# A change to a kernel

A Trainium2 kernel in raw Bass. Each change is traced through the code before it is run; then its result is given, and at the end why.

## The inputs

From the reference program:

~~~python
kernel_name = 'mk_adj_preln_d2_adj_r2_d3e357'
~~~

The reference program's inputs, by name, type and shape:

~~~text
x: float32 [128, 64, 256]
adj: int32 [128, 64, 64]
L0_gnn_attn_w: float32 [3, 512]
L0_gnn_attn_b: float32 [3]
L0_gnn_W1: float32 [3, 256, 1024]
L0_gnn_b1: float32 [3, 1024]
L0_gnn_W2: float32 [3, 1024, 256]
L0_gnn_b2: float32 [3, 256]
L0_gnn_g1: float32 [3, 256]
L0_gnn_beta1: float32 [3, 256]
L0_gnn_g2: float32 [3, 256]
L0_gnn_beta2: float32 [3, 256]
L1_gnn_weights: float32 [2, 256, 256]
L1_gnn_bias: float32 [16, 256]
~~~

## The kernel

This version passes the check below. Parts that the changes do not touch are left out, as marked.

~~~python
from contextlib import ExitStack
import concourse.bass as bass
from concourse import mybir
F32 = mybir.dt.float32
F16 = mybir.dt.float16
I32 = mybir.dt.int32
ALU = mybir.AluOpType
ACT = mybir.ActivationFunctionType
AX_X = mybir.AxisListType.X
P = 128
N = 64
D = 256
K = D // P
F = 4 * D
C = F // P
L = 3
LABELS = 16
R = 4
# ... lines 19 to 21 left out
RING = 4
# ... lines 23 to 25 left out
SA = 16.0
SP = 256.0
SW = 64.0
SL = 16.0
FFN_LAG = 3
class Unit:
    def __init__(self, B, j, units):
        self.B, self.j, self.units = B, j, units
        self.fixed = isinstance(B, int)
        self.p = j // TEAM % L
    def there(self):
        return not self.fixed or 0 <= self.B * TURN + self.j < self.units
    def group(self):
        return self.B * TEAM + (self.j // TURN * TEAM + self.j % TEAM)
    def turns_of_two(self):
        return self.B * (TEAM // 2) + ((self.j // TURN * TEAM + self.j % TEAM) // 2 + 1)
    def ends(self):
        return self.p == L - 1 and self.there()
    def starts(self):
        return self.p == 0 and self.there()
    def done(self, each, n=0):
        if not self.fixed:
            return self.B * (TURN * each) + (self.j * each + n)
        k = self.B * TURN + self.j
        return min(max(k, 0), self.units) * each + (n if self.there() else 0)
def gnn_block(nc, x, adj, adjt_g, attn_w, attn_b, w1, b1, w2, b2, g1, g1_row, beta1, beta1_row, g2, beta2, wl, lab, out):
# ... lines 52 to 56 left out
    with ctx:
        def sb(name, shape, dt=F32):
            return ctx.enter_context(nc.sbuf_tensor(name, shape, dt))
        def psum(name, shape, dt=F32):
            return ctx.enter_context(nc.psum_tensor(name, shape, dt))
        def sem(name):
            return ctx.enter_context(nc.semaphore(name))
        w1_hi = sb("w1_hi", [P, L, K, F], F16)
        w1_lo = sb("w1_lo", [P, L, K, F], F16)
        w2_hi = sb("w2_hi", [P, L, C, D], F16)
        w2_lo = sb("w2_lo", [P, L, C, D], F16)
        wl_hi = sb("wl_hi", [P, K, D], F16)
# ... lines 69 to 75 stand in the diff
        c1_r = sb("c1_r", [P, L, D])
        b2_r = sb("b2_r", [P, L, D])
        g2_r = sb("g2_r", [P, L, D])
        beta2_r = sb("beta2_r", [P, L, D])
        attn_r = sb("attn_r", [P, L, 2, D])
        attn_b_r = sb("attn_b_r", [P, L])
        g1_c = sb("g1_c", [P, L, K])
        g1_s = sb("g1_s", [P, L, K])
        beta1_c = sb("beta1_c", [P, L, K])
        b1_c = sb("b1_c", [P, L, C])
        b1_f = sb("b1_f", [P, L, C])
        ident = sb("ident", [P, P], F16)
        blocks = sb("blocks", [P, P])
        delta = sb("delta", [P, N])
        wl_eye = sb("wl_eye", [P, K, D])
        labels = sb("labels", [P, LABELS // 2])
# ... lines 92 to 98 stand in the diff
        off = [sb(f"off{i}", [P, R, N]) for i in range(TEAM)]
        xs = [sb(f"xs{i}", [P, R, D]) for i in range(3)]
        x_hi = sb("x_hi", [P, R, D], F16)
# ... lines 102 to 104 left out
        diag = sb("diag", [P, R, N])
        score = sb("score", [P, R, N])
        leaky = sb("leaky", [P, R, N])
        row_max = sb("row_max", [P, R])
        shifted = sb("shifted", [P, R, N])
        expd = sb("expd", [P, R, N])
        row_sum = sb("row_sum", [P, R])
        row_sum_s = sb("row_sum_s", [P, R])
        inv_sum = sb("inv_sum", [P, 2, R])
        p_hi = sb("p_hi", [P, R, P], F16)
        p_lo = sb("p_lo", [P, R, P], F16)
# ... lines 116 to 126 left out
        xn = y
# ... lines 128 to 133 left out
        shift = sb("shift", [P, 4, R])
        x2 = [sb(f"x2_{i}", [P, R, D]) for i in range(2)]
        r_hi = sb("r_hi", [P, R, D], F16)
# ... lines 137 to 155 stand in the diff
        adj_loaded = sem("adj_loaded")
        x_again_loaded = sem("x_again_loaded")
        adjt_loaded = sem("adjt_loaded")
        stored = sem("stored")
        masks = sem("masks")
        halves_set = sem("halves_set")
        c1_ready = sem("c1_ready")
        rows_scaled = sem("rows_scaled")
        g1s_ready = sem("g1s_ready")
        w1_hi_ready = sem("w1_hi_ready")
        w1_lo_ready = sem("w1_lo_ready")
        w2_hi_ready = sem("w2_hi_ready")
        w2_lo_ready = sem("w2_lo_ready")
        b1_summed = sem("b1_summed")
        b1_ready = sem("b1_ready")
# ... lines 171 to 178 left out
        in_ready = sem("in_ready")
# ... lines 180 to 188 left out
        exp_ready = sem("exp_ready")
        sum_ready = sem("sum_ready")
        sum_scaled = sem("sum_scaled")
        inv_ready = sem("inv_ready")
        p_hi_ready = sem("p_hi_ready")
        p_lo_ready = sem("p_lo_ready")
        p_turned = sem("p_turned")
# ... lines 196 to 221 left out
        xn_ready = sem("xn_ready")
        xg_ready = sem("xg_ready")
        x_ready = sem("x_ready")
        x_again_ready = sem("x_again_ready")
# ... lines 226 to 229 left out
        last_norm = sem("last_norm")
        r_hi_ready = sem("r_hi_ready")
        r_lo_ready = sem("r_lo_ready")
        r_turned = sem("r_turned")
        rt_ready = sem("rt_ready")
        adjt_h_ready = sem("adjt_h_ready")
        onehot_ready = sem("onehot_ready")
        counted = sem("counted")
        counts_ready = sem("counts_ready")
# ... lines 239 to 248 stand in the diff
            with eng.Fori(1, G // TEAM - 1) as B:
                for j in range(TURN):
                    body(B, j)
# ... lines 252 to 255 left out
        block = ctx.enter_context(nc.Block())
        def wait(eng, semaphore, value):
            if not isinstance(value, int) or value > 0:
# ... lines 259 to 275 stand in the diff
                sp.wait_ge(w2_lo_ready, L)
                sp.dma_start(stage2[:, 0:2 * K, :], wl).then_inc(stage2_in, 16)
                sp.dma_start(lab_f[:, :], lab).then_inc(lab_in, 16)
            def body(B, j):
                coming, e, v, a3 = (Unit(B, j + i, U) for i in (4, 3, -1, -3))
                if j == -BEFORE:
                    sp.dma_start(x_in[e.j % 2][:, :, :], x_g[0]).then_inc(x_loaded[e.j % 2], 16)
                if coming.starts():
                    n = coming.group()
                    wait(sp, in_ready, (n - 1) * R)
                    sp.dma_start(x_in[coming.j % 2][:, :, :], x_g[n]).then_inc(x_loaded[coming.j % 2], 16)
                if e.starts():
# ... lines 288 to 302 stand in the diff
                        sp.dma_start(adjt_in[s * N:(s + 1) * N, :], adjt_g[n]).then_inc(adjt_loaded, 16)
                if a3.ends():
                    g = a3.group()
                    sp.wait_ge(result_ready, g * 2 + 2)
                    sp.dma_start(out_g[g], result[:, :, :]).then_inc(stored, 16)
            program(sp, body)
            sp.wait_ge(stored, 16 * G)
        @block.gpsimd
        def _(pool):
# ... lines 312 to 320 left out
            nc.gpsimd.memset(p_hi[:, :, :], 0.0)
            nc.gpsimd.memset(p_lo[:, :, :], 0.0).then_inc(masks, 1)
            pool.wait_ge(masks, 1)
            mark(delta[:, :], [[-1, N]], 0).then_inc(masks, 1)
            pool.wait_ge(masks, 2)
            mark(delta[:, :], [[-1, N]], -N).then_inc(masks, 1)
# ... lines 327 to 339 stand in the diff
                nc.gpsimd.tensor_tensor(shift[:, ln, :], neg_mean[:, ln, :], rstd[:, ln, :], ALU.mult).then_inc(done, 1)
            def body(B, j):
                a2, v, now, w, e = (Unit(B, j + i, U) for i in (-2, -1, 0, 1, 3))
                if e.starts():
                    n = e.group()
                    pool.wait_ge(in_var, n * 2 + 2)
                    wait(pool, in_ready, n * R)
                    scale_and_shift(LN_IN, in_rstd, n * 2 + 1)
                if w.there():
# ... lines 349 to 354 stand in the diff
                    nc.gpsimd.tensor_tensor(x_again[:, :, :], x_again[:, :, :], rows_of(beta2_r, L - 1), ALU.add).then_inc(x_again_ready, 1)
                if w.there():
                    pool.wait_ge(u_var, w.done(2, 2))
# ... lines 358 to 360 left out
                    nc.gpsimd.tensor_tensor(hb[w.j % 2][:, :, :], h[:, :, :], rows_of(g1_r, w.p), ALU.mult).then_inc(hg_ready, 1)
                if v.there():
                    pool.wait_ge(y_var, v.done(2, 2))
                    scale_and_shift(LN_Y, y_rstd, v.done(2, 1))
                if w.there():
                    pool.wait_ge(hg_ready, w.done(1, 1))
                    nc.gpsimd.tensor_tensor(hb[w.j % 2][:, :, :], hb[w.j % 2][:, :, :], rows_of(c1_r, w.p), ALU.add).then_inc(hb_ready, 1)
                if a2.ends():
                    g = a2.group()
# ... lines 370 to 396 stand in the diff
                act.wait_ge(wl_steps, 2)
                nc.scalar.activation(wl_hi[:, :, :], wl_eye[:, :, :], ACT.Copy, scale=SL).then_inc(wl_hi_ready, 1)
                act.wait_ge(lab_in, 16)
# ... lines 400 to 409 stand in the diff
                            act.wait_ge(b1_ready, now.p + 1)
                        act.wait_ge(hidden, now.done(C, c + 1))
                        wait(act, act_lo_ready, now.done(C, c + 1 - RING))
                        nc.scalar.activation(act32[:, c % RING, :], ps_h[c % 2][:, :], ACT.Gelu, bias=b1_f[:, now.p, c:c + 1],
                                             scale=1.0 / (SA * SW)).then_inc(act_ready, 1)
                        act.wait_ge(act_ready, now.done(C, c + 1))
                        wait(act, second, now.done(2 * C, 2 * (c + 1 - RING)))
                        nc.scalar.activation(act_hi[:, c % RING, :], act32[:, c % RING, :], ACT.Copy, scale=SA).then_inc(act_hi_ready, 1)
                    if c == 0 and a3.ends():
                        g = a3.group()
                        act.wait_ge(counted, g + 1)
                        nc.scalar.activation(counts[:, :], ps_counts, ACT.Copy, scale=SL).then_inc(counts_ready, 1)
                    if c == 0 and w.there():
                        act.wait_ge(p_turned, w.done(1, 1))
                        wait(act, mixed, w.done(2))
                        nc.scalar.activation(pt[:, :, :, :].rearrange("p s r i -> p (s r i)"), ps_t[:, :],
                                             ACT.Copy).then_inc(pt_ready, 1)
                    if c == 1 and a3.ends():
                        g = a3.group()
                        act.wait_ge(r_turned, g * 2 + 1)
                        nc.scalar.activation(rt[:, 0, :, :], ps_s[:, :, :], ACT.Copy).then_inc(rt_ready, 1)
# ... lines 431 to 441 stand in the diff
                        act.wait_ge(u_rstd, w.done(2, 2))
                        for r in range(R):
                            nc.scalar.activation(h[:, r, :], u[:, r, :], ACT.Identity, bias=shift[:, LN_U, r:r + 1],
                                                 scale=rstd[:, LN_U, r:r + 1]).then_inc(h_ready, 1)
                    if c == 4 and s.there():
                        act.wait_ge(shift_ready, s.done(1, 1))
                        wait(act, p_lo_ready, s.done(2))
                        nc.scalar.activation(expd[:, :, :], shifted[:, :, :], ACT.Exp).then_inc(exp_ready, 1)
                    if c == 5 and v.there():
# ... lines 451 to 460 left out
                    if c in (1, 2) and e.starts():
                        n = e.group()
                        act.wait_ge(in_rstd, n * 2 + 2)
                        wait(act, u_ready, upto(now, R))
                        for r in HALVES[c - 1]:
                            nc.scalar.activation(xs[j % 3][:, r, :], x_in[e.j % 2][:, r, :], ACT.Relu, bias=shift[:, LN_IN, r:r + 1],
                                                 scale=rstd[:, LN_IN, r:r + 1]).then_inc(in_ready, 1)
                    if c == 7 and a2.ends():
                        g = a2.group()
                        act.wait_ge(last_rstd, g * 2 + 2)
                        wait(act, r_lo_ready, g)
# ... lines 472 to 477 stand in the diff
            dve.wait_ge(masks, 1)
            for s in range(2):
                rows = slice(s * N, (s + 1) * N)
                nc.vector.memset(blocks[rows, rows], 1.0)
                for l in range(LABELS // 2):
                    label = l + s * (LABELS // 2)
# ... lines 484 to 499 stand in the diff
                for s in range(2):
                    wait(dve, wl_steps, s)
                    nc.vector.tensor_tensor(wl_eye[:, :, :], wl_eye[:, :, :], both[:, :, s, :], ALU.add).then_inc(wl_steps, 1)
                dve.wait_ge(wl_hi_ready, 2)
                nc.vector.scalar_tensor_tensor(out=wl_lo[:, :, :], in0=wl_eye[:, :, :], scalar=SL, in1=wl_hi[:, :, :],
                                               op0=ALU.mult, op1=ALU.subtract).then_inc(wl_ready, 1)
                nc.vector.scalar_tensor_tensor(out=lab_lo[:, :], in0=lab_f[:, :], scalar=SL, in1=lab_hi[:, :],
                                               op0=ALU.mult, op1=ALU.subtract).then_inc(wl_ready, 1)
# ... lines 508 to 510 left out
            def aggregate(ln, mv_done, mv_value, var_done, eps=EPS, scale=1.0):
                for r in range(R):
                    nc.vector.bn_aggr(mv[:, ln, r, :], stats[:, ln, r, :]).then_inc(mv_done, 1)
                dve.wait_ge(mv_done, mv_value)
                nc.vector.tensor_scalar(var[:, ln, :], mv[:, ln, :, 1], eps, scale, ALU.add, ALU.mult).then_inc(var_done, 1)
# ... lines 516 to 539 stand in the diff
                                nc.vector.tensor_tensor_reduce(dots_junk[:, i, :], xs[s.j % 3][:, r, :], attn_r[:, s.p, i, :], 1.0 / SA,
                                                               attn_b_r[:, s.p:s.p + 1] if i == 0 else 0.0, ALU.mult, ALU.add,
                                                               s_ij[:, s.j % 2, i, r:r + 1]).then_inc(dots_ready, 1)
                    if c == 1 and s.there():
                        dve.wait_ge(dots_ready, s.done(2 * R, 2 * R))
# ... lines 545 to 557 stand in the diff
                        dve.wait_ge(inv_ready, w.done(1, 1))
                        for r in range(R):
                            if r % 2 == 0:
                                dve.wait_ge(mixed, w.done(2, r // 2 + 1))
                            nc.vector.scalar_tensor_tensor(out=u[:, r, :], in0=ps_a[r // 2][:, r % 2, :],
                                                           scalar=inv_sum[:, w.j % 2, r:r + 1], in1=xs[w.j % 3][:, r, :],
                                                           op0=ALU.mult, op1=ALU.add).then_inc(u_ready, 1)
                        dve.wait_ge(u_ready, w.done(R, R))
                        statistics(LN_U, u, u_stats)
# ... lines 567 to 573 stand in the diff
                                                           in1=hb[v.j % 2][:, 2 * i:2 * i + 2, :], op0=ALU.mult,
                                                           op1=ALU.add).then_inc(y_ready, 1)
                    if c == 3 and s.there():
                        dve.wait_ge(spread, s.done(1, 1))
                        dve.wait_ge(off_ready, s.group() + 1)
                        for r in range(R):
                            nc.vector.scalar_tensor_tensor(out=score[:, r, :], in0=ps_s32[:, r * N:(r + 1) * N],
                                                           scalar=s_ij[:, s.j % 2, 0, r:r + 1], in1=off[s.j % TEAM][:, r, :],
                                                           op0=ALU.add, op1=ALU.add).then_inc(scored, 1)
# ... lines 583 to 593 left out
                    if c == 4 and w.there():
                        dve.wait_ge(h_ready, w.done(R, R))
                        wait(dve, h_turned, w.done(2))
                        nc.vector.tensor_scalar(h_hi[:, :, :], h[:, :, :], SA, None, ALU.mult).then_inc(h_hi_ready, 1)
                        dve.wait_ge(h_hi_ready, w.done(1, 1))
                        nc.vector.scalar_tensor_tensor(out=h_lo[:, :, :], in0=h[:, :, :], scalar=SA, in1=h_hi[:, :, :],
                                                       op0=ALU.mult, op1=ALU.subtract).then_inc(h_lo_ready, 1)
                    if c == 5 and e.starts():
                        n = e.group()
                        dve.wait_ge(adj_loaded, n * 16 + 16)
                        nc.vector.tensor_tensor(adj_f[:, :, :], adj_in[:, :, :], delta[:, :].unsqueeze(1).to_broadcast([P, R, N]),
                                                ALU.add).then_inc(adj_f_ready, 1)
                        dve.wait_ge(adj_f_ready, n + 1)
# ... lines 607 to 613 stand in the diff
                        wait(dve, stored, g * 16)
                        i = c - 5
                        dve.wait_ge(mapped, g * 2 + i + 1)
# ... lines 617 to 649 stand in the diff
                        n = coming.group()
                        dve.wait_ge(x_loaded[coming.j % 2], coming.turns_of_two() * 16)
                        wait(dve, in_rstd, n * 2)
# ... lines 653 to 657 left out
                    if last_step:
                        dve.wait_ge(last_stats, a2.group() * R + R)
                    if entry_step:
                        dve.wait_ge(in_stats, coming.group() * R + R)
                    of, chunk = (v, C - 1) if c == 0 else (now, c - 1)
                    if of.there():
                        dve.wait_ge(act_hi_ready, of.done(C, chunk + 1))
                        nc.vector.scalar_tensor_tensor(out=act_lo[:, chunk % RING, :], in0=act32[:, chunk % RING, :], scalar=SA,
                                                       in1=act_hi[:, chunk % RING, :], op0=ALU.mult,
                                                       op1=ALU.subtract).then_inc(act_lo_ready, 1)
                    if tail_step:
                        aggregate(LN_Y, y_mv, v.done(R, R), y_var)
                    if mix_step:
                        aggregate(LN_U, u_mv, w.done(R, R), u_var, eps=EPS * SA ** 2)
                    if last_step:
# ... lines 673 to 688 stand in the diff
                for k in range(K):
                    for n, (a, b) in enumerate(((w1_hi, 0), (w1_hi, 1), (w1_lo, 0))):
                        mm = nc.tensor.matmul(ps_h[c % 2][:, :], a[:, v.p, k, c * P:(c + 1) * P], ht[v.j % 2][:, b, k, :],
                                              start=(k == 0 and n == 0), stop=(k == K - 1 and n == 2))
                mm.then_inc(hidden, 1)
            def second_product(v, c):
                pe.wait_ge(act_lo_ready, v.done(C, c + 1))
                for r in range(R):
                    if c == 0 and r % 2 == 0:
                        wait(pe, y_ready, v.done(2, r // 2 - 1))
                    for n, (a, b) in enumerate(((act_hi, w2_hi), (act_hi, w2_lo), (act_lo, w2_hi))):
                        mm = nc.tensor.matmul(ps_f[r // 2][:, r % 2, :], a[:, c % RING, r * P:(r + 1) * P], b[:, v.p, c, :],
                                              start=(c == 0 and r % 2 == 0 and n == 0), stop=(c == C - 1 and n == 2),
                                              skip_group_check=True)
                    if r % 2:
                        mm.then_inc(second, 1)
            def turn(to_hi, hi, to_lo, lo, done):
                for to, of in ((to_hi, hi), (to_lo, lo)):
                    for r in range(R):
                        for k in range(K):
                            mm = nc.tensor.transpose(to[:, k, r * P:(r + 1) * P], of[:, r, k * P:(k + 1) * P], ident[:, :])
                    mm.then_inc(done, 1)
            ps_t_k = ps_t[:, :].rearrange("p (k r) -> p k r", k=K)
            pe.wait_ge(masks, MASK_STEPS)
# ... lines 713 to 727 stand in the diff
                    if c == 0 and w.there():
                        pe.wait_ge(p_lo_ready, w.done(2, 2))
                        wait(pe, ht_ready, upto(now, 2))
                        for i, of in enumerate((p_hi, p_lo)):
                            for r in range(R):
                                mm = nc.tensor.transpose(ps_t[:, (i * R + r) * P:(i * R + r + 1) * P], of[:, r, :], ident[:, :])
                        mm.then_inc(p_turned, 1)
                    if c == 1 and a3.ends():
                        g = a3.group()
                        pe.wait_ge(r_lo_ready, g + 1)
                        wait(pe, ht_ready, upto(now, 2))
                        wait(pe, pt_ready, upto(w, 1))
                        turn(ps_s, r_hi, ps_t_k, r_lo, r_turned)
                    if c == 1 and w.there():
# ... lines 742 to 749 left out
                        for r in range(R):
                            for n, (a, b) in enumerate(((0, x_hi), (0, x_lo), (1, x_hi))):
                                mm = nc.tensor.matmul(ps_a[r // 2][:, r % 2, :], pt[:, a, r, :], b[:, r, :],
# ... lines 753 to 762 left out
                    if c in (3, 4) and a3.ends():
# ... lines 764 to 768 left out
                        for r in HALVES[c - 3]:
                            tile = slice(r * P, (r + 1) * P)
                            for n, (a, b) in enumerate(((0, wl_hi), (0, wl_lo), (1, wl_hi))):
                                for k in range(K):
# ... lines 773 to 775 left out
                            mm = nc.tensor.matmul(ps_a[r // 2][:, r % 2, :], counts[:, tile], lab_lo[:, :], start=False, stop=True)
                            if r % 2:
                                mm.then_inc(mapped, 1)
                    if c == 6 and w.there():
                        pe.wait_ge(h_lo_ready, w.done(1, 1))
                        wait(pe, scored, upto(s, R))
                        wait(pe, pt_ready, upto(w, 1))
# ... lines 783 to 788 stand in the diff
                            pe.wait_ge(result_ready, g * 2 - 1)
                        pe.wait_ge(onehot_ready, g * 2 + 2)
                        wait(pe, u_ready, upto(w, R))
                        for l in range(LABELS // 2):
                            mm = nc.tensor.matmul(ps_counts, pick[:, l, :], onehot[:, l, :],
                                                  start=(l == 0), stop=(l == LABELS // 2 - 1))
                        mm.then_inc(counted, 1)
                    if c < FFN_LAG and v.there():
                        second_product(v, c + C - FFN_LAG)
                    if c >= FFN_LAG and now.there():
                        second_product(now, c - FFN_LAG)
            program(pe, body)
def kernel(x, adj, L0_gnn_attn_w, L0_gnn_attn_b, L0_gnn_W1, L0_gnn_b1, L0_gnn_W2, L0_gnn_b2, L0_gnn_g1, L0_gnn_beta1,
# ... lines 802 to 810 left out
    def row(a):
# ... lines 812 to 838 left out
~~~

## The check

Each version is built for the chip and then run in the instruction-level simulator with its race detector on. The run must end, and the outputs must be finite and agree with the reference within bounds. A version can fail by a data race, a semaphore race, a deadlock, NaN or inf, wrong values, a read of memory that it has not written, or a refusal by the build. The simulator fills memory that was never written with NaN and refuses most reads of bytes that still belong to an earlier tile. The race detector takes semaphore waits and drains, with what follows from them, as order. Queue order serves between TensorE's matmuls and transposes, except in the row-tile case below; on another engine it does not order a compute instruction's write after an earlier compute instruction's read, whatever the distance. It also counts as data races, when nothing orders them, two engines on one PSUM bank and 32-partition quadrant, reads included; two matmuls from different row tiles of one tiling mode into one bank and quadrant; and two Pool instructions in which different Q7 cores both read or both write the same 16 partitions, the cores being counted from each operand's start partition. A wait on an engine's compute instruction covers its earlier compute instructions. Most reads of SBUF or PSUM bytes last written under another tensor's name are refused, padding included.

## Change 1, to the kernel above

~~~diff
--- before.py
+++ after.py
@@ -69,7 +69,7 @@
         wl_lo = sb("wl_lo", [P, K, D], F16)
         lab_hi = sb("lab_hi", [LABELS, D], F16)
         lab_lo = sb("lab_lo", [LABELS, D], F16)
-        stage1 = sb("stage1", [P, K, F])
+        stage1 = [sb(f"stage1_{i}", [P, K, F]) for i in range(2)]
         stage2 = sb("stage2", [P, C, D])
         lab_f = sb("lab_f", [LABELS, D])
         g1_r = sb("g1_r", [P, L, D])
@@ -92,7 +92,6 @@
         pick = sb("pick", [P, LABELS // 2, LABELS], F16)
         half = sb("half", [P, R])
         x_in = [sb(f"x_in{i}", [P, R, D]) for i in range(2)]
-        x_again = sb("x_again", [P, R, D])
         adj_in = sb("adj_in", [P, R, N], I32)
         adjt_in = sb("adjt_in", [P, ROWS], I32)
         adj_f = sb("adj_f", [P, R, N])
@@ -137,19 +136,23 @@
         r_lo = sb("r_lo", [P, R, D], F16)
         rt = sb("rt", [P, 2, K, ROWS], F16)
         adjt_h = sb("adjt_h", [P, ROWS], F16)
+        x_again = stage1[1][:, 0, :].rearrange("p (r d) -> p r d", r=R)
         onehot = stage2[:, :, :].bitcast(F16).rearrange("p l (s d) -> p (l s d)", s=2).rearrange("p (l r) -> p l r", r=ROWS)
         counts = sb("counts", [LABELS, ROWS], F16)
-        last_n = stage1[:, 0, :].rearrange("p (r d) -> p r d", r=R)
-        result = stage1[:, 1, :].rearrange("p (r d) -> p r d", r=R)
+        last_n = stage1[0][:, 0, :].rearrange("p (r d) -> p r d", r=R)
+        result = stage1[0][:, 1, :].rearrange("p (r d) -> p r d", r=R)
         ps_h = [psum(f"ps_h{i}", [P, ROWS]) for i in range(2)]
         ps_f = [psum(f"ps_f{i}", [P, 2, D]) for i in range(2)]
         ps_a = [psum(f"ps_a{i}", [P, 2, D]) for i in range(2)]
         ps_s = psum("ps_s", [P, K, ROWS], F16)
         ps_t = psum("ps_t", [P, 2 * ROWS], F16)
         ps_s32 = ps_s[:, :, :].rearrange("p k r -> p (k r)").bitcast(F32)
+        ps_b1 = (ps_f[0][:, 0, :], ps_f[1][:, 0, :], ps_h[1][:, :])
         ps_counts = ps_a[0][0:LABELS, :, :].rearrange("p s d -> p (s d)")
-        consts_in = sem("consts_in")
-        stage1_in = sem("stage1_in")
+        columns_in = sem("columns_in")
+        attn_in = sem("attn_in")
+        rows_in = sem("rows_in")
+        stage1_in = [sem(f"stage1_in{i}") for i in range(2)]
         stage2_in = sem("stage2_in")
         lab_in = sem("lab_in")
         x_loaded = [sem(f"x_loaded{i}") for i in range(2)]
@@ -239,10 +242,10 @@
         mapped = sem("mapped")
         result_ready = sem("result_ready")
         MASK_STEPS = 6
-        CONSTS = 10
         HALVES = (range(0, R // 2), range(R // 2, R))
         U = G * L
         BEFORE, AFTER = 3, 3
+        W1_SLOTS, W2_SLOTS, LAST_MAP_SLOT = {0: 1, 2: 2}, {1: 1, 3: 2}, 5
         def program(eng, body):
             for j in range(-BEFORE, TURN):
                 body(0, j)
@@ -259,17 +262,21 @@
                 eng.wait_ge(semaphore, value)
         @block.sync
         def _(sp):
-            def load_constants():
+            def load_columns():
                 for tile, row in ((g1_c, g1), (beta1_c, beta1), (b1_c, b1)):
-                    sp.dma_start(tile[:, :, :], row).then_inc(consts_in, 16)
-                sp.dma_start(attn_r[:, :, :, :].rearrange("p l s d -> p (l s d)"), attn_w.to_broadcast([P, L * 2 * D])).then_inc(consts_in, 16)
-                sp.dma_start(attn_b_r[:, :], attn_b.to_broadcast([P, L])).then_inc(consts_in, 16)
+                    sp.dma_start(tile[:, :, :], row).then_inc(columns_in, 16)
+            def load_attention():
+                sp.dma_start(attn_r[:, :, :, :].rearrange("p l s d -> p (l s d)"), attn_w.to_broadcast([P, L * 2 * D])).then_inc(attn_in, 16)
+                sp.dma_start(attn_b_r[:, :], attn_b.to_broadcast([P, L])).then_inc(attn_in, 16)
+            def load_rows():
                 for tile, row in ((g1_r, g1_row), (c1_r, beta1_row), (b2_r, b2), (g2_r, g2), (beta2_r, beta2)):
-                    sp.dma_start(tile[:, :, :].rearrange("p l d -> p (l d)"), row.to_broadcast([P, L * D])).then_inc(consts_in, 16)
-            def load_layer(l):
-                wait(sp, w1_lo_ready, K * l)
-                wait(sp, b1_summed, l)
-                sp.dma_start(stage1[:, :, :], w1[l].rearrange("(k p) f -> p k f", p=P)).then_inc(stage1_in, 16)
+                    sp.dma_start(tile[:, :, :].rearrange("p l d -> p (l d)"), row.to_broadcast([P, L * D])).then_inc(rows_in, 16)
+            def load_w1(l):
+                if l >= 2:
+                    sp.wait_ge(w1_lo_ready, K * (l - 1))
+                    sp.wait_ge(b1_summed, l - 1)
+                sp.dma_start(stage1[l % 2][:, :, :], w1[l].rearrange("(k p) f -> p k f", p=P)).then_inc(stage1_in[l % 2], 16)
+            def load_w2(l):
                 wait(sp, w2_lo_ready, l)
                 sp.dma_start(stage2[:, :, :], w2[l].rearrange("(c p) d -> p c d", p=P)).then_inc(stage2_in, 16)
             def load_last_map():
@@ -288,15 +295,22 @@
                     n = e.group()
                     wait(sp, adj_f_ready, n)
                     sp.dma_start(adj_in[:, :, :], adj_g[n]).then_inc(adj_loaded, 16)
-                if j == -BEFORE:
-                    load_constants()
-                if j < 0:
-                    load_layer(j + BEFORE)
-                if e.fixed and B == 0 and j == 0:
+                if j == -3:
+                    load_columns()
+                    load_attention()
+                    load_w1(0)
+                    load_w2(0)
+                    load_w1(1)
+                    load_rows()
+                if j == -2:
+                    load_w1(2)
+                if e.fixed and B == 0 and j in W2_SLOTS:
+                    load_w2(W2_SLOTS[j])
+                if e.fixed and B == 0 and j == LAST_MAP_SLOT:
                     load_last_map()
                 if v.ends():
                     n = v.group()
-                    wait(sp, x_ready, Unit(B, j - 2, U).done(1, 1))
+                    wait(sp, x_ready, Unit(B, j - 2, U).done(2, 2))
                     sp.dma_start(x_again[:, :, :], x_g[n]).then_inc(x_again_loaded, 16)
                     wait(sp, adjt_h_ready, n)
                     for s in range(2):
@@ -327,13 +341,9 @@
             mark(ident[:, :], [[-1, P]], 0).then_inc(masks, 1)
             mark(wl_eye[:, 0, :], [[-1, D]], 0).then_inc(masks, 1)
             mark(wl_eye[:, 1, :], [[-1, D]], P).then_inc(masks, 1)
-            pool.wait_ge(consts_in, 16 * CONSTS)
-            nc.gpsimd.tensor_tensor(c1_r[:, :, :], c1_r[:, :, :], b2_r[:, :, :], ALU.add).then_inc(c1_ready, 1)
-            pool.wait_ge(c1_ready, 1)
-            pool.wait_ge(rows_scaled, 2)
             pool.wait_ge(masks, MASK_STEPS)
-            def rows_of(tile, l):
-                return tile[:, l, :].unsqueeze(1).to_broadcast([P, R, D])
+            def rows_of(tile, l, tiles=R):
+                return tile[:, l, :].unsqueeze(1).to_broadcast([P, tiles, D])
             def scale_and_shift(ln, done, value):
                 nc.gpsimd.tensor_tensor(rstd[:, ln, :], var[:, ln, :], half[:, :], ALU.pow).then_inc(done, 1)
                 pool.wait_ge(done, value)
@@ -349,6 +359,11 @@
                     pool.wait_ge(x_hi_ready, w.done(1, 1))
                     wait(pool, mixed, w.done(2))
                     nc.gpsimd.tensor_tensor(x_lo[:, :, :], xs[w.j % 3][:, :, :], x_hi[:, :, :], ALU.subtract).then_inc(x_lo_ready, 1)
+                if j == -1:
+                    pool.wait_ge(rows_in, 16 * 5)
+                    nc.gpsimd.tensor_tensor(c1_r[:, :, :], c1_r[:, :, :], b2_r[:, :, :], ALU.add).then_inc(c1_ready, 1)
+                    pool.wait_ge(c1_ready, 1)
+                    pool.wait_ge(rows_scaled, 2)
                 if v.ends():
                     g = v.group()
                     pool.wait_ge(x_again_loaded, g * 16 + 16)
@@ -370,27 +385,30 @@
                     pool.wait_ge(last_var, g * 2 + 2)
                     scale_and_shift(LN_LAST, last_rstd, g * 2 + 1)
                 if v.there():
-                    pool.wait_ge(xn_ready, v.done(R, R))
                     if v.p < L - 1:
                         to, rest = xs[j % 3], rows_of(beta2_r, v.p)
                         wait(pool, u_ready, upto(now, R))
                     else:
                         to, rest = x2[v.j % 2], x_again[:, :, :]
                         wait(pool, result_ready, (v.group() - 1) * 2)
-                    nc.gpsimd.tensor_tensor(to[:, :, :], xn[:, :, :], rows_of(g2_r, v.p), ALU.mult).then_inc(xg_ready, 1)
-                    pool.wait_ge(xg_ready, v.done(1, 1))
-                    if v.p == L - 1:
-                        pool.wait_ge(x_again_ready, v.group() + 1)
-                    nc.gpsimd.tensor_tensor(to[:, :, :], to[:, :, :], rest, ALU.add).then_inc(x_ready, 1)
+                    for i in range(2):
+                        half_rows = slice(2 * i, 2 * i + 2)
+                        pool.wait_ge(xn_ready, v.done(R, R // 2 * (i + 1)))
+                        nc.gpsimd.tensor_tensor(to[:, half_rows, :], xn[:, half_rows, :], rows_of(g2_r, v.p, 2), ALU.mult).then_inc(xg_ready, 1)
+                        pool.wait_ge(xg_ready, v.done(2, i + 1))
+                        if v.p == L - 1 and i == 0:
+                            pool.wait_ge(x_again_ready, v.group() + 1)
+                        nc.gpsimd.tensor_tensor(to[:, half_rows, :], to[:, half_rows, :], rest[:, half_rows, :], ALU.add).then_inc(x_ready, 1)
             program(pool, body)
         @block.scalar
         def _(act):
-            def prepare(l):
+            def prepare_w1(l):
                 act.wait_ge(g1s_ready, 1)
-                act.wait_ge(stage1_in, 16 * (l + 1))
+                act.wait_ge(stage1_in[l % 2], 16 * (l // 2 + 1))
                 for k in range(K):
-                    nc.scalar.activation(w1_hi[:, l, k, :], stage1[:, k, :], ACT.Copy,
+                    nc.scalar.activation(w1_hi[:, l, k, :], stage1[l % 2][:, k, :], ACT.Copy,
                                          scale=g1_s[:, l, k:k + 1]).then_inc(w1_hi_ready, 1)
+            def prepare_w2(l):
                 act.wait_ge(stage2_in, 16 * (l + 1))
                 nc.scalar.activation(w2_hi[:, l, :, :], stage2[:, :, :], ACT.Copy, scale=SW).then_inc(w2_hi_ready, 1)
             def prepare_last():
@@ -400,10 +418,6 @@
                 nc.scalar.activation(lab_hi[:, :], lab_f[:, :], ACT.Copy, scale=SL).then_inc(wl_hi_ready, 1)
             def body(B, j):
                 a3, a2, v, now, w, s, e = (Unit(B, j + i, U) for i in (-3, -2, -1, 0, 1, 2, 3))
-                if j < 0:
-                    prepare(j + BEFORE)
-                if now.fixed and B == 0 and j == 1:
-                    prepare_last()
                 for c in range(C):
                     if now.there():
                         if now.fixed and c == 0:
@@ -431,11 +445,11 @@
                         act.wait_ge(r_turned, g * 2 + 2)
                         nc.scalar.activation(rt[:, 1, :, :].rearrange("p k r -> p (k r)"), ps_t[:, :],
                                              ACT.Copy).then_inc(rt_ready, 1)
-                    if c == 2 and s.there():
+                    if c == 1 and s.there():
                         if s.p == 0:
                             act.wait_ge(in_ready, s.group() * R + R)
                         else:
-                            act.wait_ge(x_ready, a2.done(1, 1))
+                            act.wait_ge(x_ready, a2.done(2, 2))
                         wait(act, mixed, s.done(2))
                         nc.scalar.activation(x_hi[:, :, :], xs[s.j % 3][:, :, :], ACT.Copy).then_inc(x_hi_ready, 1)
                     if c == 3 and w.there():
@@ -472,6 +486,19 @@
                         for r in range(R):
                             nc.scalar.activation(last_n[:, r, :], x2[a2.j % 2][:, r, :], ACT.Relu, bias=shift[:, LN_LAST, r:r + 1],
                                                  scale=rstd[:, LN_LAST, r:r + 1]).then_inc(last_norm, 1)
+                        act.wait_ge(last_norm, g * R + R)
+                        wait(act, r_turned, g * 2)
+                        nc.scalar.activation(r_hi[:, :, :], last_n[:, :, :], ACT.Copy).then_inc(r_hi_ready, 1)
+                    if c == 3 and j == -BEFORE:
+                        prepare_w1(0)
+                        prepare_w2(0)
+                    if c == 7 and now.fixed and B == 0:
+                        if j in W1_SLOTS:
+                            prepare_w1(W1_SLOTS[j])
+                        if j in W2_SLOTS:
+                            prepare_w2(W2_SLOTS[j])
+                        if j == LAST_MAP_SLOT:
+                            prepare_last()
             program(act, body)
         @block.vector
         def _(dve):
@@ -484,16 +511,20 @@
                     nc.vector.memset(labels[rows, l:l + 1], float(label))
                     set_last = nc.vector.memset(pick[rows, l, label:label + 1], 1.0)
             set_last.then_inc(halves_set, 1)
-            def prepare(l):
+            dve.wait_ge(masks, MASK_STEPS)
+            dve.wait_ge(halves_set, 1)
+            def prepare_w1(l):
                 for k in range(K):
                     dve.wait_ge(w1_hi_ready, K * l + k + 1)
-                    nc.vector.scalar_tensor_tensor(out=w1_lo[:, l, k, :], in0=stage1[:, k, :], scalar=g1_s[:, l, k:k + 1],
+                    nc.vector.scalar_tensor_tensor(out=w1_lo[:, l, k, :], in0=stage1[l % 2][:, k, :], scalar=g1_s[:, l, k:k + 1],
                                                    in1=w1_hi[:, l, k, :], op0=ALU.mult, op1=ALU.subtract).then_inc(w1_lo_ready, 1)
-                dve.wait_ge(b1_summed, l + 1)
-                nc.vector.tensor_tensor(b1_f[:, l, :], ps_f[0][:, 0, 0:C], b1_c[:, l, :], ALU.add).then_inc(b1_ready, 1)
+            def prepare_w2(l):
                 dve.wait_ge(w2_hi_ready, l + 1)
                 nc.vector.scalar_tensor_tensor(out=w2_lo[:, l, :, :], in0=stage2[:, :, :], scalar=SW, in1=w2_hi[:, l, :, :],
                                                op0=ALU.mult, op1=ALU.subtract).then_inc(w2_lo_ready, 1)
+            def prepare_b1(l):
+                dve.wait_ge(b1_summed, l + 1)
+                nc.vector.tensor_tensor(b1_f[:, l, :], ps_b1[l][:, 0:C], b1_c[:, l, :], ALU.add).then_inc(b1_ready, 1)
             def prepare_last():
                 dve.wait_ge(stage2_in, 16 * (L + 1))
                 both = stage2[:, 0:2 * K, :].rearrange("p (k s) o -> p k s o", s=2)
@@ -516,24 +547,46 @@
                 nc.vector.tensor_scalar(neg_mean[:, ln, :], mv[:, ln, :, 0], -1.0, None, ALU.mult).then_inc(var_done, 1)
             def body(B, j):
                 a3, a2, v, now, w, s, e = (Unit(B, j + i, U) for i in (-3, -2, -1, 0, 1, 2, 3))
-                if j < 0:
-                    if j == -BEFORE:
-                        dve.wait_ge(halves_set, 1)
-                        dve.wait_ge(masks, MASK_STEPS)
-                        dve.wait_ge(consts_in, 16 * CONSTS)
-                        nc.vector.tensor_scalar(g1_s[:, :, :], g1_c[:, :, :], SW, None, ALU.mult).then_inc(g1s_ready, 1)
-                        dve.wait_ge(g1s_ready, 1)
-                        for row in (g2_r, beta2_r):
-                            nc.vector.tensor_scalar(row[:, 0:L - 1, :], row[:, 0:L - 1, :], SA, None, ALU.mult).then_inc(rows_scaled, 1)
-                    prepare(j + BEFORE)
-                if now.fixed and B == 0 and j == 1:
-                    prepare_last()
                 for c in range(C):
+                    if c == 0 and a3.ends():
+                        g = a3.group()
+                        wait(dve, r_turned, g * 2)
+                        dve.wait_ge(r_hi_ready, g + 1)
+                        nc.vector.tensor_tensor(r_lo[:, :, :], last_n[:, :, :], r_hi[:, :, :], ALU.subtract).then_inc(r_lo_ready, 1)
+                    if c in (0, 4) and a2.ends():
+                        g = a2.group()
+                        if c == 0:
+                            dve.wait_ge(adjt_loaded, g * 32 + 32)
+                            nc.vector.tensor_copy(adjt_h[:, :], adjt_in[:, :]).then_inc(adjt_h_ready, 1)
+                            dve.wait_ge(adjt_h_ready, g + 1)
+                            wait(dve, counted, g)
+                        for l in range(LABELS // 4) if c == 0 else range(LABELS // 4, LABELS // 2):
+                            one = nc.vector.tensor_scalar(onehot[:, l, :], adjt_h[:, :], labels[:, l:l + 1], None, ALU.is_equal)
+                        one.then_inc(onehot_ready, 1)
+                    if c == 6 and s.there():
+                        dve.wait_ge(exp_ready, s.done(1, 1))
+                        wait(dve, p_turned, s.done(1))
+                        nc.vector.tensor_reduce(row_sum[:, :], expd[:, :, :], AX_X, ALU.add).then_inc(sum_ready, 1)
+                        for i in range(2):
+                            rows = slice(i * N, (i + 1) * N)
+                            nc.vector.tensor_scalar(p_hi[rows, :, rows], expd[rows, :, :], SP, None, ALU.mult).then_inc(p_hi_ready, 1)
+                        for i in range(2):
+                            rows = slice(i * N, (i + 1) * N)
+                            dve.wait_ge(p_hi_ready, s.done(2, i + 1))
+                            nc.vector.scalar_tensor_tensor(out=p_lo[rows, :, rows], in0=expd[rows, :, :], scalar=SP,
+                                                           in1=p_hi[rows, :, rows], op0=ALU.mult,
+                                                           op1=ALU.subtract).then_inc(p_lo_ready, 1)
+                        dve.wait_ge(sum_ready, s.done(1, 1))
+                        nc.vector.tensor_scalar(row_sum_s[:, :], row_sum[:, :], SP, None, ALU.mult).then_inc(sum_scaled, 1)
+                        dve.wait_ge(sum_scaled, s.done(1, 1))
+                        nc.vector.reciprocal(inv_sum[:, s.j % 2, :], row_sum_s[:, :]).then_inc(inv_ready, 1)
+                    if c == 0 and j == -2:
+                        dve.wait_ge(attn_in, 16 * 2)
                     if c in (0, 1) and s.there():
                         if s.p == 0:
-                            dve.wait_ge(in_ready, s.group() * R + R)
+                            dve.wait_ge(in_ready, s.group() * R + R // 2 * (c + 1))
                         else:
-                            dve.wait_ge(x_ready, a2.done(1, 1))
+                            dve.wait_ge(x_ready, a2.done(2, c + 1))
                         for r in HALVES[c]:
                             for i in range(2):
                                 wait(dve, dots_ready, s.done(2 * R, 2 * r + i - 1))
@@ -545,13 +598,6 @@
                         wait(dve, spread, s.done(1))
                         nc.vector.tensor_tensor(diag[:, :, :], delta[:, :].unsqueeze(1).to_broadcast([P, R, N]),
                                                 s_ij[:, s.j % 2, 1, :].unsqueeze(2).to_broadcast([P, R, N]), ALU.mult).then_inc(diag_ready, 1)
-                    if c == 0 and a3.ends():
-                        g = a3.group()
-                        dve.wait_ge(last_norm, g * R + R)
-                        wait(dve, r_turned, g * 2)
-                        nc.vector.tensor_copy(r_hi[:, :, :], last_n[:, :, :]).then_inc(r_hi_ready, 1)
-                        dve.wait_ge(r_hi_ready, g + 1)
-                        nc.vector.tensor_tensor(r_lo[:, :, :], last_n[:, :, :], r_hi[:, :, :], ALU.subtract).then_inc(r_lo_ready, 1)
                     mix_step = c == 2 and w.there()
                     if mix_step:
                         wait(dve, hg_ready, w.done(1))
@@ -567,7 +613,7 @@
                     tail_step = c == 3 and v.there()
                     if tail_step:
                         dve.wait_ge(hb_ready, v.done(1, 1))
-                        wait(dve, xg_ready, v.done(1))
+                        wait(dve, xg_ready, v.done(2))
                         for i in range(2):
                             dve.wait_ge(second, v.done(2 * C, 2 * C - 1 + i))
                             nc.vector.scalar_tensor_tensor(out=y[:, 2 * i:2 * i + 2, :], in0=ps_f[i][:, :, :], scalar=1.0 / (SA * SW),
@@ -607,7 +653,7 @@
                         nc.vector.tensor_scalar(off[e.j % TEAM][:, :, :], adj_f[:, :, :], 0.0, MASKED, ALU.is_le, ALU.mult).then_inc(off_ready, 1)
                     last_step = c == 5 and a2.ends()
                     if last_step:
-                        dve.wait_ge(x_ready, a2.done(1, 1))
+                        dve.wait_ge(x_ready, a2.done(2, 2))
                         statistics(LN_LAST, x2[a2.j % 2], last_stats)
                     if c in (5, 6) and a3.ends():
                         g = a3.group()
@@ -617,33 +663,6 @@
                         nc.vector.scalar_tensor_tensor(out=result[:, 2 * i:2 * i + 2, :], in0=ps_a[i][:, :, :],
                                                        scalar=1.0 / (SL * SL), in1=x2[a3.j % 2][:, 2 * i:2 * i + 2, :],
                                                        op0=ALU.mult, op1=ALU.add).then_inc(result_ready, 1)
-                    if c in (4, 7) and a2.ends():
-                        g = a2.group()
-                        if c == 4:
-                            dve.wait_ge(adjt_loaded, g * 32 + 32)
-                            nc.vector.tensor_copy(adjt_h[:, :], adjt_in[:, :]).then_inc(adjt_h_ready, 1)
-                            dve.wait_ge(adjt_h_ready, g + 1)
-                            wait(dve, counted, g)
-                        for l in range(LABELS // 4) if c == 4 else range(LABELS // 4, LABELS // 2):
-                            one = nc.vector.tensor_scalar(onehot[:, l, :], adjt_h[:, :], labels[:, l:l + 1], None, ALU.is_equal)
-                        one.then_inc(onehot_ready, 1)
-                    if c == 6 and s.there():
-                        dve.wait_ge(exp_ready, s.done(1, 1))
-                        wait(dve, p_turned, s.done(1))
-                        nc.vector.tensor_reduce(row_sum[:, :], expd[:, :, :], AX_X, ALU.add).then_inc(sum_ready, 1)
-                        for i in range(2):
-                            rows = slice(i * N, (i + 1) * N)
-                            nc.vector.tensor_scalar(p_hi[rows, :, rows], expd[rows, :, :], SP, None, ALU.mult).then_inc(p_hi_ready, 1)
-                        for i in range(2):
-                            rows = slice(i * N, (i + 1) * N)
-                            dve.wait_ge(p_hi_ready, s.done(2, i + 1))
-                            nc.vector.scalar_tensor_tensor(out=p_lo[rows, :, rows], in0=expd[rows, :, :], scalar=SP,
-                                                           in1=p_hi[rows, :, rows], op0=ALU.mult,
-                                                           op1=ALU.subtract).then_inc(p_lo_ready, 1)
-                        dve.wait_ge(sum_ready, s.done(1, 1))
-                        nc.vector.tensor_scalar(row_sum_s[:, :], row_sum[:, :], SP, None, ALU.mult).then_inc(sum_scaled, 1)
-                        dve.wait_ge(sum_scaled, s.done(1, 1))
-                        nc.vector.reciprocal(inv_sum[:, s.j % 2, :], row_sum_s[:, :]).then_inc(inv_ready, 1)
                     coming = Unit(B, j + 4, U) if c == 7 else e
                     entry_step = c == 7 and coming.starts() or j == -BEFORE and c == 0
                     if entry_step:
@@ -673,16 +692,37 @@
                         aggregate(LN_LAST, last_mv, a2.group() * R + R, last_var, scale=SL ** -2)
                     if entry_step:
                         aggregate(LN_IN, in_mv, coming.group() * R + R, in_var, scale=SA ** -2)
+                    if c == 3 and j == -BEFORE:
+                        dve.wait_ge(columns_in, 16 * 3)
+                        nc.vector.tensor_scalar(g1_s[:, :, :], g1_c[:, :, :], SW, None, ALU.mult).then_inc(g1s_ready, 1)
+                        dve.wait_ge(g1s_ready, 1)
+                        prepare_w1(0)
+                    if c == 3 and j == -2:
+                        prepare_b1(0)
+                        prepare_w2(0)
+                        prepare_b1(1)
+                    if c == 0 and j == -1:
+                        dve.wait_ge(rows_in, 16 * 5)
+                        for row in (g2_r, beta2_r):
+                            nc.vector.tensor_scalar(row[:, 0:L - 1, :], row[:, 0:L - 1, :], SA, None, ALU.mult).then_inc(rows_scaled, 1)
+                    if c == 4 and j == -1:
+                        prepare_b1(2)
+                    if c == 7 and now.fixed and B == 0:
+                        if j in W1_SLOTS:
+                            prepare_w1(W1_SLOTS[j])
+                        if j in W2_SLOTS:
+                            prepare_w2(W2_SLOTS[j])
+                        if j == LAST_MAP_SLOT:
+                            prepare_last()
             program(dve, body)
         @block.tensor
         def _(pe):
             def prepare(l):
-                pe.wait_ge(consts_in, 16 * CONSTS)
-                pe.wait_ge(stage1_in, 16 * (l + 1))
-                wait(pe, b1_ready, l)
+                pe.wait_ge(columns_in, 16 * 3)
+                pe.wait_ge(stage1_in[l % 2], 16 * (l // 2 + 1))
                 for c in range(C):
                     for k in range(K):
-                        mm = nc.tensor.matmul(ps_f[0][:, 0, c:c + 1], stage1[:, k, c * P:(c + 1) * P], beta1_c[:, l, k:k + 1],
+                        mm = nc.tensor.matmul(ps_b1[l][:, c:c + 1], stage1[l % 2][:, k, c * P:(c + 1) * P], beta1_c[:, l, k:k + 1],
                                               start=(k == 0), stop=(k == K - 1))
                 mm.then_inc(b1_summed, 1)
             def first_product(v, c):
@@ -713,15 +753,13 @@
             pe.wait_ge(halves_set, 1)
             def body(B, j):
                 a3, a2, v, now, w, s, e = (Unit(B, j + i, U) for i in (-3, -2, -1, 0, 1, 2, 3))
-                if j < 0:
-                    prepare(j + BEFORE)
                 for c in range(C):
                     if now.there():
                         if c == 0:
                             pe.wait_ge(ht_ready, now.done(2, 2))
                             if now.fixed and B == 0:
-                                pe.wait_ge(w1_lo_ready, K * L)
-                                pe.wait_ge(w2_lo_ready, L)
+                                pe.wait_ge(w1_lo_ready, K * (now.p + 1))
+                                pe.wait_ge(w2_lo_ready, now.p + 1)
                                 pe.wait_ge(b1_ready, L)
                         wait(pe, act_ready, now.done(C, c - 1))
                         first_product(now, c)
@@ -783,6 +821,8 @@
                         if a3.ends():
                             pe.wait_ge(rt_ready, a3.group() * 2 + 2)
                         turn(ps_s, h_hi, ps_t_k, h_lo, h_turned)
+                    if (j, c) in ((-3, 3), (-2, 3), (-1, 3)):
+                        prepare(j + 3)
                     if c == 7 and a2.ends():
                         g = a2.group()
                         if a3.ends():
~~~

### Trace

1. Hunks in order.
 - Buffers: `stage1` becomes two tensors. `x_again` becomes a view of `stage1[1]`; `last_n` and `result` are views of `stage1[0]`.
 - PSUM: `ps_b1` puts the b1 sums in `ps_f[0]`, `ps_f[1]` and `ps_h[1]`.
 - Semaphores: `consts_in` splits into `columns_in`, `attn_in` and `rows_in`; `stage1_in` is a pair. Slot tables are added.
 - SP: loads are reordered; the x_again wait uses `done(2, 2)`.
 - Pool: the c1 sum moves to j=-1; xg and x go in two halves, two increments each per unit.
 - ACT: `prepare` is split and moved, x_hi moves from c=2 to c=1, and r_hi arrives at c=7.
 - DVE: r_lo, onehot and the p_hi block move to the head of the chunk loop, onehot from c 4/7 to 0/4; the prepares move; dots wait by halves.
 - PE: `prepare` at c=3 of j=-3, -2, -1; weight waits per layer.

2. Geometry. `s` = j+2 takes its input from `a2` = j-2, so TEAM is 4 and TURN 12: units 0-3 have p=0, 4-7 p=1, 8-11 p=2. `to = xs[j % 3]` for v=j-1 is unit j+3's slot, which agrees.

3. Does the added stage fit? The change is +8192 (second stage) -4096 (x_again) per partition. Summing in bytes: weights, maps and labels 52224; stages 16384+8192; lab_f 1024; rows 15360; attn_r 6144; small columns about 300; masks to `half` about 3400; x_in 8192; adj tiles 4096; off 4096; xs 12288; x_hi and x_lo 4096; junk and s_ij about 2100; score group 5120; p 2048; small sums about 100; x2 8192; r 4096; rt 4096; adjt_h and counts 2048; norm statistics about 800. The hidden lines must hold pt 2048, u 4096, hb 8192, h_hi/h_lo 4096, ht 8192, act32 8192, act_hi/act_lo 8192 and y 4096. The total is near 211.5 thousand against about 212,800 (the Trainium skill's SBUF page gives about 208 KiB usable).
 A separate `h` of 4096 would break this. Its declaration is left out. However, u's writer does `wait(dve, hg_ready, w.done(1))`, and hg reads h, just as y's writer waits for xg, which reads `xn = y`. That points to h sharing u's bytes. The sum then fits with about 1.3 KB left, though it cannot be closed from printed lines alone.

4. Startup, SP. At j=-3: x_in, adj, columns, attention, w1(0), w2(0), w1(1), rows; none of these constants waits. At j=-2 `load_w1(2)` waits w1_lo_ready 2 and b1_summed 1. Is there a cycle? DVE j=-3 c=3 waits columns_in 48, makes g1_s, then waits w1_hi_ready. ACT j=-3 c=3 waits g1s_ready and stage1_in[0] 16. PE (-3,3) needs columns_in 48 and stage1_in[0] 16. All come from SP j=-3. ACT's earlier in_ready needs Pool's in_rstd, and Pool no longer waits for constants there. No cycle.

5. Startup, b1. DVE j=-2 c=3 waits b1_summed 1, w2_hi_ready 1, b1_summed 2. PE (-2,3) needs stage1_in[1] 16, issued at j=-3; its preceding spread needs diag, made at DVE c=1. PE (-1,3) needs stage1_in[0] 32, from `load_w1(2)`. DVE reads ps_h[1] at j=-1 c=4. Can PE collide with a DVE read now that `wait(pe, b1_ready, l)` is gone? The three sums sit in three 2 KiB banks, and the next writers, unit 0's products, follow `pe.wait_ge(b1_ready, L)`. Closed. The bank-wide clear by `start` leaves data of finished columns intact.

6. Completion counts. columns_in, attn_in and rows_in are only waited at 48, 32 and 80, their full totals. The second stage1_in[0] DMA follows w1_lo_ready and b1_summed, both behind waits on the first. stage2 loads each wait for the previous w2_lo. No partial count can mislead a waiter.

7. Later layers. w1(1) is prepared at j=0, w2(1) at 1, w1(2) at 2, w2(2) at 3. PE at j=4 needs 4 and 2, at j=8 6 and 3; all lie earlier. SP reaches `load_w2(1)` at j=1 after only adj_f_ready 3 at j=0, made by DVE at j=-1 c=5. At j=5 the last map needs w2_lo_ready 3, from j=3. ACT and DVE prepare_last exchange wl_steps 2 and wl_hi_ready 2 in order.

8. Rows. Pool j=-1 waits rows_in 80, adds c1, then rows_scaled 2. DVE supplies these at j=-1 c=0; its waits before that, in_ready for unit 1, come from j=-2. hg and hb follow in Pool's order behind the c1_ready wait. attn_r's first read is unit 0 at j=-2, after the attn_in wait.

9. Aliases. x_again's first DMA is at j=9 and waits x_ready 16 (unit 7). Unit 7's chain passes DVE, ACT and PE work after their layer-1 reads of stage1[1], so it covers them. At j=10 the value is 18, unit 8's final add, the last reader of x_again. The view keeps the tensor's name. last_n is first written at step 10 after last_rstd, past w1(2)'s reads. onehot's first write at step 10 follows prepare_last's stage2 reads, covered through wl_steps 2 and wl_hi_ready.

10. Half counts. Unit k gives xg and x 2k+1, 2k+2. Pool waits `v.done(2, i + 1)`; dots wait `a2.done(2, c + 1)` and read rows 0-1, then 2-3; x_hi and statistics wait 2k+2. y's rewrite waits xg `done(2)`. The x2 reuse wait on result_ready stays ahead of both halves. `rest[:, half_rows, :]` slices a broadcast or plain view legally.

11. r_hi on ACT. It waits last_norm and r_turned 2g, and earlier r_lo_ready g, so neither PE nor DVE still reads it. DVE's r_lo waits r_hi_ready g+1, which carries last_norm; PE waits r_lo_ready. The r_turned needed at ACT c=7 is made at PE c=1 of that step or earlier. No cycle.

12. x_hi at c=1 waits mixed through unit w, in the same step. PE's mix at c=1 needs pt (ACT c=0) and presumably x_lo (Pool, from x_hi of the previous step); the left-out waits of 742-749 are not guessed. ACT's rt copies precede x_hi, so PE's transpose is served first. No visible edge returns to x_hi.

13. onehot at c=0. adjt_loaded 32g+32 comes from SP one step earlier; counted g from PE c=7 of the previous step, before PE's blocked product. Is adjt_h overwritten while DVE's previous onehot reads are unordered? Those end at c=4; `dve.wait_ge(last_stats, ...)` at c=5 of that step waits on later DVE work and covers them, in the drain steps too.

14. The p_hi block moves ahead of result within c=6; exp comes from ACT c=4 and p_turned from an earlier step, and mapped does not depend on it. Closed.

15. Nothing printed leads to a failure. The riskiest new access is the x_again DMA into stage1[1], closed by `x_ready, Unit(B, j - 2, U).done(2, 2)`. The remaining doubt is the SBUF total of step 3, then the left-out PE waits. The forecast is a pass.

Verdict before the run: it passes the check (chance of passing: 77 in 100).

### Result

The version passed the check.

## Why change 1 passed

A near version failed with a data race:

~~~text
PsumBankConflict: PSUM bank conflict (core 0): DVE READ(ps_f0) and the earlier PE WRITE(ps_f0) both use PSUM bank 2, partitions 0-31, and nothing orders them: the earlier instruction is PE instruction #31 and engine DVE is only synchronized with PE instructions through #17.
Prior Instruction I-10217 :  PE Matmult out=[dt.float32@ps_f0_set+14:[[512, 128], [1, 1]]] in=[dt.float32@beta1_c_set+3:[[6, 128], [1, 1]], dt.float32@stage1_1_set+1792:[[2048, 128], [1, 128]]] start_tensor_calc=False stop_tensor_calc=True tile_size=(128, 128) tile_position=(0, 0) 
[cut]
~~~

From that version to this one:

~~~diff
--- before.py
+++ after.py
@@ -148,4 +148,5 @@
         ps_t = psum("ps_t", [P, 2 * ROWS], F16)
         ps_s32 = ps_s[:, :, :].rearrange("p k r -> p (k r)").bitcast(F32)
+        ps_b1 = (ps_f[0][:, 0, :], ps_f[1][:, 0, :], ps_h[1][:, :])
         ps_counts = ps_a[0][0:LABELS, :, :].rearrange("p s d -> p (s d)")
         columns_in = sem("columns_in")
@@ -524,5 +525,5 @@
             def prepare_b1(l):
                 dve.wait_ge(b1_summed, l + 1)
-                nc.vector.tensor_tensor(b1_f[:, l, :], ps_f[0][:, 0, l * C:(l + 1) * C], b1_c[:, l, :], ALU.add).then_inc(b1_ready, 1)
+                nc.vector.tensor_tensor(b1_f[:, l, :], ps_b1[l][:, 0:C], b1_c[:, l, :], ALU.add).then_inc(b1_ready, 1)
             def prepare_last():
                 dve.wait_ge(stage2_in, 16 * (L + 1))
@@ -701,8 +702,9 @@
                         prepare_w2(0)
                         prepare_b1(1)
-                    if c == 4 and j == -1:
+                    if c == 0 and j == -1:
                         dve.wait_ge(rows_in, 16 * 5)
                         for row in (g2_r, beta2_r):
                             nc.vector.tensor_scalar(row[:, 0:L - 1, :], row[:, 0:L - 1, :], SA, None, ALU.mult).then_inc(rows_scaled, 1)
+                    if c == 4 and j == -1:
                         prepare_b1(2)
                     if c == 7 and now.fixed and B == 0:
@@ -721,5 +723,5 @@
                 for c in range(C):
                     for k in range(K):
-                        mm = nc.tensor.matmul(ps_f[0][:, 0, l * C + c:l * C + c + 1], stage1[l % 2][:, k, c * P:(c + 1) * P], beta1_c[:, l, k:k + 1],
+                        mm = nc.tensor.matmul(ps_b1[l][:, c:c + 1], stage1[l % 2][:, k, c * P:(c + 1) * P], beta1_c[:, l, k:k + 1],
                                               start=(k == 0), stop=(k == K - 1))
                 mm.then_inc(b1_summed, 1)
~~~

The easiest place to break was the b1 sum. The change drops `wait(pe, b1_ready, l)` from PE's `prepare`; in the kernel before the change that line kept layer l's matmuls off `ps_f[0]` until DVE had read layer l-1.

Now `prepare(1)` at PE (-2, 3) may run while DVE does `prepare_b1(0)` after only `b1_summed` 1. The line that keeps this safe is `ps_b1 = (ps_f[0][:, 0, :], ps_f[1][:, 0, :], ps_h[1][:, :])`: three tensors in three 2 KiB banks. Later writers, unit 0's products, follow `pe.wait_ge(b1_ready, L)`.

The near version kept all three sums in `ps_f[0]`, in disjoint columns. Its message shows PE writing column 14, which is 1 * 8 + 6, from `stage1_1`: layer 1, c = 6. The DVE instruction is cut off; it is likely `prepare_b1(0)` reading columns 0 to 7. Disjoint columns do not help. The deciding rule, in the check, the message and the Trainium skill's PSUM page alike, is bank and 32-partition quadrant, reads included.

On a chip the near layout would risk PSUM_COLLISION; this is not run.

The trace in hindsight. The forecast was right. Step 5 decided it: it named the lost `b1_ready` wait and closed it with three banks and `b1_ready, L`.

Step 14 is false in "p_turned from an earlier step". `wait(dve, p_turned, s.done(1))` asks for units through j+1, and PE turns unit w = j+1 at c=0 of the same step.

Step 3 guessed that h shares u's bytes; the result settles only that the build found room. Step 12's "presumably x_lo" and step 5's spread rested on left-out lines; the pass settles that no deadlock arises there.

To carry over. When a change drops the wait between PE matmuls and another engine's read of the previous result in PSUM, and nothing else orders them, check that the two results lie in different banks or 32-partition quadrants, because disjoint columns of one bank and quadrant still conflict.
